# Graph network kernel: rework of the start-up phase (combined gate weights, edge keys, encoder copies, first normalisation order, weight-load semaphores)

A Trainium2 kernel in raw Bass, reviewed for correctness before it was run.

## The reference

~~~python
import numpy as np
import jax
import jax.numpy as jnp
def _softmax(x, axis=-1):
    return jax.nn.softmax(x, axis=axis)
def _gelu(x):
    return jax.nn.gelu(x, approximate=True)
def _silu(x):
    return jax.nn.silu(x)
def _sigmoid(x):
    return jax.nn.sigmoid(x)
def _layernorm(x, axis=-1, eps=1e-05):
    m = jnp.mean(x, axis=axis, keepdims=True)
    v = jnp.var(x, axis=axis, keepdims=True)
    return (x - m) / jnp.sqrt(v + eps)
def _scatter_add(tgt, idx, src, axis=0):
    return tgt.at[idx].add(src)
def _segment_sum(src, seg, n):
    return jax.ops.segment_sum(src, seg, n)
kernel_name = 'mk_gnn_preln_d2_gnn_r32_f0a046'
def setup_inputs(seed: int=0):
    np.random.seed(seed)
    _w = jnp.asarray
    def _rec_inputs():
        import jax
        import jax.numpy as jnp
        _gk = jax.random.key(seed)
        x = -0.000202 + 1 * jax.random.normal(jax.random.fold_in(_gk, 1), (3125, 128), jnp.float32)
        _s = jax.random.randint(jax.random.fold_in(_gk, 2), (25000,), 0, 3125, jnp.int32)
        _d = jax.random.randint(jax.random.fold_in(_gk, 3), (25000,), 0, 3125, jnp.int32)
        _loop = jnp.arange(3125, dtype=jnp.int32)
        src = jnp.concatenate([_s, _d, _loop])
        dst = jnp.concatenate([_d, _s, _loop])
        _o = jnp.argsort(dst, stable=True)
        src = src[_o]
        dst = dst[_o]
        return (x, src, dst)
    x, src, dst = _rec_inputs()
    def _L0_gnn_setup():
        import jax, jax.numpy as jnp
        import numpy as np
        N, E, F, H, L = (50000, 18750, 128, 128, 5)
        key = jax.random.key(seed)
        ks = jax.random.split(key, 16)
        s = 1.0 / np.sqrt(H)
        u = lambda k, shape: jax.random.uniform(k, shape, jnp.float32, -s, s)
        return {'x': jax.random.normal(ks[0], (N, F), jnp.float32), 'edge_index': jax.random.randint(ks[1], (2, E), 0, N, jnp.int64), 'enc_w1': u(ks[2], (H, F)), 'enc_b1': u(ks[3], (H,)), 'enc_w2': u(ks[4], (H, H)), 'enc_b2': u(ks[5], (H,)), 'conv_w': u(ks[6], (L, H, H)), 'gru_wih': u(ks[7], (3 * H, H)), 'gru_whh': u(ks[8], (3 * H, H)), 'gru_bih': u(ks[9], (3 * H,)), 'gru_bhh': u(ks[10], (3 * H,)), 'dec_w1': u(ks[11], (H, H)), 'dec_b1': u(ks[12], (H,)), 'dec_w2': u(ks[13], (F, H)), 'dec_b2': u(ks[14], (F,))}
    _L0_gnn_all = _L0_gnn_setup()
    _L0_gnn_in = {k: v for k, v in _L0_gnn_all.items() if k in ('enc_w1', 'enc_b1', 'enc_w2', 'enc_b2', 'conv_w', 'gru_wih', 'gru_whh', 'gru_bih', 'gru_bhh', 'dec_w1', 'dec_b1', 'dec_w2', 'dec_b2')}
    del _L0_gnn_all
    def _L1_gnn_setup():
        import jax, jax.numpy as jnp
        import numpy as np
        N_NODES = 50000
        def _norm_adj(num_nodes, edge_index):
            row, col = (edge_index[0], edge_index[1])
            loop = jnp.arange(num_nodes, dtype=edge_index.dtype)
            row = jnp.concatenate([row, loop])
            col = jnp.concatenate([col, loop])
            ones = jnp.ones(row.shape[0], dtype=jnp.float32)
            deg = jax.ops.segment_sum(ones, row, num_segments=num_nodes)
            dinv = jnp.clip(deg, 1.0) ** (-0.5)
            v = dinv[row] * dinv[col]
            return (row, col, v)
        def _spmm(row, col, v, x, num_nodes):
            return jax.ops.segment_sum(v[:, None] * x[col], row, num_segments=num_nodes)
        key = jax.random.key(seed)
        ks = jax.random.split(key, 6)
        in_dim, hidden_dim, out_dim = (128, 256, 128)
        n_edges = 25000
        x = jax.random.normal(ks[0], (N_NODES, in_dim), dtype=jnp.float32)
        edge_index = jax.random.randint(ks[1], (2, n_edges), 0, N_NODES, dtype=jnp.int32)
        W1 = jax.random.normal(ks[2], (hidden_dim, in_dim), dtype=jnp.float32) * (1.0 / np.sqrt(in_dim))
        b1 = jax.random.normal(ks[3], (hidden_dim,), dtype=jnp.float32) * 0.01
        W2 = jax.random.normal(ks[4], (out_dim, hidden_dim), dtype=jnp.float32) * (1.0 / np.sqrt(hidden_dim))
        b2 = jax.random.normal(ks[5], (out_dim,), dtype=jnp.float32) * 0.01
        return {'x': x, 'edge_index': edge_index, 'W1': W1, 'b1': b1, 'W2': W2, 'b2': b2}
    _L1_gnn_all = _L1_gnn_setup()
    _L1_gnn_in = {k: v for k, v in _L1_gnn_all.items() if k in ('W1', 'b1', 'W2', 'b2')}
    del _L1_gnn_all
    return {'x': x, 'src': src, 'dst': dst, 'L0_gnn_enc_w1': _L0_gnn_in['enc_w1'], 'L0_gnn_enc_b1': _L0_gnn_in['enc_b1'], 'L0_gnn_enc_w2': _L0_gnn_in['enc_w2'], 'L0_gnn_enc_b2': _L0_gnn_in['enc_b2'], 'L0_gnn_conv_w': _L0_gnn_in['conv_w'], 'L0_gnn_gru_wih': _L0_gnn_in['gru_wih'], 'L0_gnn_gru_whh': _L0_gnn_in['gru_whh'], 'L0_gnn_gru_bih': _L0_gnn_in['gru_bih'], 'L0_gnn_gru_bhh': _L0_gnn_in['gru_bhh'], 'L0_gnn_dec_w1': _L0_gnn_in['dec_w1'], 'L0_gnn_dec_b1': _L0_gnn_in['dec_b1'], 'L0_gnn_dec_w2': _L0_gnn_in['dec_w2'], 'L0_gnn_dec_b2': _L0_gnn_in['dec_b2'], 'L1_gnn_W1': _L1_gnn_in['W1'], 'L1_gnn_b1': _L1_gnn_in['b1'], 'L1_gnn_W2': _L1_gnn_in['W2'], 'L1_gnn_b2': _L1_gnn_in['b2']}
def reference(x, src, dst, L0_gnn_enc_w1, L0_gnn_enc_b1, L0_gnn_enc_w2, L0_gnn_enc_b2, L0_gnn_conv_w, L0_gnn_gru_wih, L0_gnn_gru_whh, L0_gnn_gru_bih, L0_gnn_gru_bhh, L0_gnn_dec_w1, L0_gnn_dec_b1, L0_gnn_dec_w2, L0_gnn_dec_b2, L1_gnn_W1, L1_gnn_b1, L1_gnn_W2, L1_gnn_b2):
    import jax
    import jax.numpy as jnp
    def _L0_gnn_ref(x, edge_index, enc_w1, enc_b1, enc_w2, enc_b2, conv_w, gru_wih, gru_whh, gru_bih, gru_bhh, dec_w1, dec_b1, dec_w2, dec_b2):
        import jax, jax.numpy as jnp
        import numpy as np
        N, E, F, H, L = (50000, 18750, 128, 128, 5)
        src, dst = (edge_index[0], edge_index[1])
        n_nodes = x.shape[0]
        h = jnp.maximum(x @ enc_w1.T + enc_b1, 0.0) @ enc_w2.T + enc_b2
        def step(h, w):
            m = h @ w
            agg = jax.ops.segment_sum(m[src], dst, num_segments=n_nodes)
            gi = agg @ gru_wih.T + gru_bih
            gh = h @ gru_whh.T + gru_bhh
            ir, iz, i_n = jnp.split(gi, 3, axis=1)
            hr, hz, h_n = jnp.split(gh, 3, axis=1)
            r = jax.nn.sigmoid(ir + hr)
            z = jax.nn.sigmoid(iz + hz)
            n = jnp.tanh(i_n + r * h_n)
            return ((1.0 - z) * n + z * h, None)
        h, _ = jax.lax.scan(step, h, conv_w)
        h = jnp.maximum(h, 0.0)
        out = jnp.maximum(h @ dec_w1.T + dec_b1, 0.0) @ dec_w2.T + dec_b2
        return jax.nn.sigmoid(out)
    def _L1_gnn_ref(x, edge_index, W1, b1, W2, b2):
        import jax, jax.numpy as jnp
        import numpy as np
        N_NODES = 50000
        def _norm_adj(num_nodes, edge_index):
            row, col = (edge_index[0], edge_index[1])
            loop = jnp.arange(num_nodes, dtype=edge_index.dtype)
            row = jnp.concatenate([row, loop])
            col = jnp.concatenate([col, loop])
            ones = jnp.ones(row.shape[0], dtype=jnp.float32)
            deg = jax.ops.segment_sum(ones, row, num_segments=num_nodes)
            dinv = jnp.clip(deg, 1.0) ** (-0.5)
            v = dinv[row] * dinv[col]
            return (row, col, v)
        def _spmm(row, col, v, x, num_nodes):
            return jax.ops.segment_sum(v[:, None] * x[col], row, num_segments=num_nodes)
        n = x.shape[0]
        row, col, v = _norm_adj(n, edge_index)
        h = _spmm(row, col, v, x, n)
        h = jax.nn.relu(h @ W1.T + b1)
        h = _spmm(row, col, v, h, n)
        return h @ W2.T + b2
    edge_index = jnp.stack([src, dst])
    h = jnp.maximum(_layernorm(x, axis=-1), 0.0)
    x = x + _L0_gnn_ref(h, edge_index, L0_gnn_enc_w1, L0_gnn_enc_b1, L0_gnn_enc_w2, L0_gnn_enc_b2, L0_gnn_conv_w, L0_gnn_gru_wih, L0_gnn_gru_whh, L0_gnn_gru_bih, L0_gnn_gru_bhh, L0_gnn_dec_w1, L0_gnn_dec_b1, L0_gnn_dec_w2, L0_gnn_dec_b2)
    h = jnp.maximum(_layernorm(x, axis=-1), 0.0)
    x = x + _L1_gnn_ref(h, edge_index, L1_gnn_W1, L1_gnn_b1, L1_gnn_W2, L1_gnn_b2)
    return x
_drawn_inputs = setup_inputs
def setup_inputs(seed=0):
    import zlib
    import numpy as np
    out = dict(_drawn_inputs(seed))
    spreads = {}
    factors = {'L0_gnn_enc_w1': 3.483,
     'L0_gnn_enc_b1': 5.794,
     'L0_gnn_enc_w2': 3.378,
     'L0_gnn_enc_b2': 8.987,
     'L0_gnn_conv_w': 3.669,
     'L0_gnn_gru_wih': 2.794,
     'L0_gnn_gru_whh': 21.931,
     'L0_gnn_gru_bih': 200.0,
     'L0_gnn_gru_bhh': 200.0,
     'L0_gnn_dec_b1': 8.0,
     'L0_gnn_dec_b2': 5.099,
     'L1_gnn_b1': 8.0,
     'L1_gnn_b2': 5.617}
    for name, (base, spread) in spreads.items():
        noise = np.random.default_rng([zlib.crc32(name.encode()), seed]).standard_normal(out[name].shape)
        drawn = base * np.exp(spread * noise) if base else spread * noise
        out[name] = jnp.asarray(drawn.astype(out[name].dtype))
    for name, factor in factors.items():
        out[name] = (out[name] * factor).astype(out[name].dtype)
    return out
~~~

## The kernel before

This version passed the check below.

Parts that the change does not touch are left out, as marked.

~~~python
import concourse.bass as bass
from concourse import mybir
from contextlib import ExitStack
def gnn_kernel(nc, x, src, dst, edges, row_ends, enc_w1T, enc_b1, enc_w2T, enc_b2, conv_wT, gru_wihT, gru_whhT,
               gru_bih, gru_bhh, dec_w1T, dec_b1, dec_w2T, dec_b2, l1_w1T, l1_b1, l1_w2T, l1_b2, out):
    F32, F16, BF16, I32 = mybir.dt.float32, mybir.dt.float16, mybir.dt.bfloat16, mybir.dt.int32
    FP8 = mybir.dt.float8e3
    ALU, ACT, AX = mybir.AluOpType, mybir.ActivationFunctionType, mybir.AxisListType
    N, F = x.shape
    E = src.shape[0]
    L = conv_wT.shape[0]
    G = 3 * F
    HID = l1_w1T.shape[1]
    P = 128
    GP = 125
    PM = GP // 16 * 16
    T = N // GP
    assert T * GP == N and (N + P - 1) // P == T
    FT = N // P
    LR = N - FT * P
    rows = lambda t: min(P, N - t * P)
    NG = (N + 2 * P - 1) // (2 * P)
    FG = N // (2 * P)
    TL = 2 * NG
    rows2 = lambda u: min(P, (N - 2 * P * (u // 2) - u % 2 + 1) // 2)
    nodes = lambda u, n0=0: slice(2 * P * (u // 2) + u % 2 - n0, 2 * P * (u // 2) + u % 2 - n0 + 2 * rows2(u) - 1, 2)
    SC = FT * P + 64
    assert LR <= 64 and FG * 2 == FT
    W = 5
    KW = 5
    PW = 128
    NW = N // W
    DP = N + 3
    assert NW * W == N and KW * PW >= NW
    RL = 5
    NR = E // RL
    assert NR * RL == E
    SL = 128
    NS = NR // GP
    assert NS * GP == NR
    J = 16
    GW = J // 2
    NBT = (NW + J - 1) // J
    BL = 4
    assert PW % J == 0
    groups = lambda b: [min(GW, NW - b * J - GW * g) for g in range(2) if NW - b * J - GW * g > 0]
    NGR = sum(len(groups(b)) for b in range(NBT))
    TOP = 4096.0
    assert TOP > KW * PW * W
    LIMIT = 1000.0
    MAGIC = 12582912.0
    TC = 4
    CH = [(t, min(TC, T - t)) for t in range(0, T, TC)]
    NC = len(CH)
    width = lambda c: min(TC * P, N - TC * P * c)
    CU = [(TC * c, min(TC, TL - TC * c)) for c in range(NC)]
    parts = lambda c: [(CU[c][0], CU[c][1], P)] if rows2(CU[c][0]) == P else [
        (u, 1, rows2(u)) for u in range(CU[c][0], CU[c][0] + CU[c][1])]
    NORMS = [(c, c + 1) for c in range(NC)]
    S0 = 64.0
    S1 = 1024.0
    scale_dram = nc.dram_tensor("scale_scratch", (T, 128), F32, kind="Internal").ap()
    comb_dram = nc.dram_tensor("comb_scratch", (L, F, G), F32, kind="Internal").ap()
    ctx = ExitStack()
    with ctx:
        def sb(name, shape, dt):
            return ctx.enter_context(nc.sbuf_tensor(name, shape, dt))
        def sem(name):
            return ctx.enter_context(nc.semaphore(name))
# ... lines 70 to 80 left out
        AT = sb("AT", [128, T * DP + 256 * NG - DP], FP8)
        CT = sb("CT", [128, NG * SC * 2], FP8)
        HT = sb("HT", [128, N], F32)
# ... lines 84 to 86 left out
        CTP = CT[:, :].bitcast(BF16).rearrange("p (g s) -> p g s", g=NG)
        CTL = sb("CTL", [128, SC], FP8)
        junk = CTL[:, 0:N]
        tail16 = H16[:, 0, TL - 1, 0, :]
        VP = sb("VP", [128, F], F16)
        ZP = sb("ZP", [128, F], F16)
# ... lines 93 to 124 left out
        PSA = ctx.enter_context(nc.psum_tensor("PSA", [128, 8, 512], F32))
        PS = [PSA[:, i, :] for i in range(8)]
# ... lines 127 to 183 left out
        STARTED = len(TILES)
        EARLY = 3
        OUT = late([P, TL, F], F32)
# ... lines 187 to 200 left out
        EC = E // T
# ... lines 202 to 208 left out
        AGG, RB, ZB, NB, IB, TB, CB = (0, 1), 2, 3, 4, 5, 6, 7
        AHEAD = 4
        ENC = 2
        KEYS_AT = {4: 1, 10: 2, 16: 3, 23: 4}
        assert all(b + 1 < k * (PW // J) for b, k in KEYS_AT.items())
        PART = {16: (0, 4), 18: (0, 5), 20: (0, 6)}
        PART.update({8 + 2 * g: (0, g) for g in range(4)})
        PART.update({17: (1, 0), 19: (1, 1)})
        PART.update({19 + g: (1, g) for g in range(2, NC)})
        PART.update({26 + g: (2, g) for g in range(NC)})
        PART.update({33 + g: (3, g) for g in range(NC)})
        COMB = [18 + l for l in range(L)]
        assert max(PART) < NBT and len(PART) == AHEAD * NC
        EA, EB, EC2 = 6, 1, 7
        agg_bank = lambda q: PS[(0, TB, 1, CB)[q] if q < AHEAD else AGG[q % 2]]
        filled = lambda w: 2 * ((w + J * W - 1) // (J * W))
        samples_loaded = sem("samples_loaded")
        row_ends_loaded = sem("row_ends_loaded"); samples_converted = sem("samples_converted")
        steps_set = sem("steps_set"); window_starts = sem("window_starts")
        compares_ready = sem("compares_ready"); samples_counted = sem("samples_counted")
        rows_found = sem("rows_found")
        edges_gathered = [sem(f"edges_gathered{k}") for k in range(KW)]
        keys_ready = sem("keys_ready"); keys_transposed = sem("keys_transposed")
        keys_copied = sem("keys_copied"); onehot_iotas = sem("onehot_iotas")
        onehots_ready = sem("onehots_ready"); windows_counted = sem("windows_counted")
        window_bank_free = sem("window_bank_free")
        ident_set = sem("ident_set"); gate_biases = sem("gate_biases")
        mhalf_set = sem("mhalf_set"); weights_loaded = sem("weights_loaded"); encoder_loaded = sem("encoder_loaded")
        weights2_loaded = sem("weights2_loaded"); x_loaded = [sem("x_loaded0"), sem("x_loaded1")]; x_reloaded = sem("x_reloaded")
        late_ones_set = sem("late_ones_set")
        variances_ready = sem("variances_ready"); roots_ready = sem("roots_ready")
        shifts_ready = sem("shifts_ready"); tile_normalized = sem("tile_normalized"); scales2_ready = sem("scales2_ready")
        x_transposed = sem("x_transposed"); x_copied = sem("x_copied"); enc1_product = sem("enc1_product")
        enc1_relu = sem("enc1_relu"); enc2_product = sem("enc2_product"); state_encoded = sem("state_encoded")
        encoded_transposed = sem("encoded_transposed")
        encoded_hi = sem("encoded_hi"); encoded_lo = sem("encoded_lo")
        comb_product = sem("comb_product"); comb_copied = sem("comb_copied"); comb_stored = sem("comb_stored")
# ... lines 246 to 291 left out
        def general_vector(dve):
# ... lines 293 to 297 left out
            def norm(k):
                for t in range(T):
                    link(nc.vector.bn_stats(stat[0:GP, 0, :], gX[:, t, :]))
                    link(nc.vector.bn_aggr(mv[0:GP, t, :], stat[0:GP, 0, :]))
                nc.vector.tensor_scalar(mv[0:GP, 0:T, 1], mv[0:GP, 0:T, 1], 1e-5, None, ALU.add).then_inc(gvariances_ready, 1)
                dve.wait_ge(groots_ready, k + 1)
                nc.vector.scalar_tensor_tensor(lnb[0:GP, 0:T], mv[0:GP, 0:T, 0], -1.0, lnsc[0:GP, 0:T], ALU.mult, ALU.mult
# ... lines 305 to 325 left out
            with dve.Fori(0, L) as l:
# ... lines 327 to 331 left out
                for c, (t0, nt) in enumerate(CH):
                    w = nt * GP
                    H = gH[:, t0 * GP:t0 * GP + w]
                    dve.wait_ge(greset_update, l * NC + (c + 1))
                    nc.vector.scalar_tensor_tensor(rS[:, 0:w], PS[NB][:, 0:w], bias[:, B_HN:B_HN + 1], rS[:, 0:w],
                                                   ALU.add, ALU.mult).then_inc(gnew_input, 1)
                    dve.wait_ge(gnew_input, l * (2 * NC) + (2 * c + 1))
                    nc.vector.tensor_tensor(rS[:, 0:w], PS[IB][:, 0:w], rS[:, 0:w], ALU.add).then_inc(gnew_input, 1)
# ... lines 340 to 380 left out
        def general_tensor(pe):
# ... lines 382 to 398 left out
            with pe.Fori(0, L) as l:
                pe.wait_ge(glayer_weights, l * 16 + 16)
                pe.wait_ge(gsum_ready, l * 2 + 2)
                for c, (t0, nt) in enumerate(CH):
                    w = nt * GP
                    H, A = gH[:, t0 * GP:t0 * GP + w], gA[:, t0 * GP:t0 * GP + w]
# ... lines 405 to 445 left out
        def general_scalar(act):
            def normalized(k):
# ... lines 448 to 453 left out
                for c, (t0, nt) in enumerate(CH):
                    act.wait_ge(gnormal_transposed, k * NC + c + 1)
                    nc.scalar.activation(gB[:, t0 * GP:(t0 + nt) * GP], PS[TB][:, 0:nt * GP], ACT.Copy).then_inc(gnormal_copied, 1)
            normalized(0)
            for c, (t0, nt) in enumerate(CH):
# ... lines 459 to 489 left out
        def _(sp):
            dsts = dst.rearrange("(p a b) -> p a b", p=GP, a=NS)
            sp.dma_start(samp_i[0:PM], dsts[0:PM]).then_inc(samples_loaded, 16)
            sp.dma_start(samp_i[PM:GP], dsts[PM:GP]).then_inc(samples_loaded, 16)
            t1 = CH[2][0]
            x_tiles = x[0:FT * P, :].rearrange("(t p) f -> p t f", p=P)
            sp.dma_start(X32[:, 0:t1, :], x_tiles[:, 0:t1, :]).then_inc(x_loaded[0], 16)
            sp.wait_ge(edges_gathered[0], 16)
            sp.dma_start(X32[:, t1:FT, :], x_tiles[:, t1:FT, :]).then_inc(x_loaded[1], 16)
            for p0, p1 in ((0, LR // 16 * 16), (LR // 16 * 16, LR)):
                sp.dma_start(X32[p0:p1, FT, :], x[FT * P + p0:FT * P + p1, :]).then_inc(x_loaded[1], 16)
            for d, v in ((convT, conv_wT.rearrange("l k m -> k l m")), (wih, gru_wihT), (whh[:, :], gru_whhT),
                         (bias[:, 6:7], dec_b1), (bias[:, 7:9], l1_b1), (bias[:, 9:12], gru_bih), (bias[:, 12:15], gru_bhh),
                         (dec1[:, :], dec_w1T), (dec2[:, :], dec_w2T), (dec2b[:, :], dec_b2.to_broadcast([128, F]))):
                sp.dma_start(d, v).then_inc(weights_loaded, 16)
            sp.wait_ge(comb_copied, L)
            sp.dma_start(comb_dram.rearrange("l k m -> k l m"), combS).then_inc(comb_stored, 16)
            sp.wait_ge(comb_stored, 16)
            for l in range(2):
                sp.dma_start(comb[:, l, :], comb_dram[l, :, :]).then_inc(comb_loaded[l], 16)
            sp.wait_ge(window_bank_free, NGR)
# ... lines 511 to 549 left out
            for (p0, p1), (u0, u1), (n0, n1) in node_pairs(NC - 1):
                sp.dma_start(X32[p0:p1, u0:u1, :], x[n0:n1, :].rearrange("(i r) f -> i r f", r=u1 - u0)
                             ).then_inc(x_reloaded, 16)
            def packed(tile, halves, done):
                for r in range(2):
                    k = rows2(TL - 2 + r)
# ... lines 556 to 610 left out
        def _(pool):
# ... lines 612 to 615 left out
            pool.iota(wtop_p, [[-W * PW, KW]], base=int(TOP), channel_multiplier=-W,
                      allow_small_or_imprecise_dtypes=True).then_inc(window_starts, 1)
            pool.memset(steps, float(RL)).then_inc(steps_set, 1)
            pool.memset(last_start, float(E - SL)).then_inc(steps_set, 1)
            pool.memset(mhalf[:, :], -0.5).then_inc(mhalf_set, 1)
            pool.memset(ident[:, :], 0.0).then_inc(ident_set, 1)
            pool.wait_ge(ident_set, 1)
# ... lines 623 to 629 left out
            for k in range(KW):
                pool.wait_ge(rows_found, k + 1)
                pool.indirect_dma_start(out=Gt[:, k, :, :].rearrange("p s h -> p (s h)"), out_offset=None, in_=edges[:, :],
                                        in_offset=bass.IndirectOffsetOnAxis(ap=idx[:, k:k + 1], axis=0)
                                        ).then_inc(edges_gathered[k], 16)
            pool.wait_ge(mhalf_set, 1)
            for n, (c0, c1) in enumerate(NORMS):
                t0, t1 = CH[c0][0], CH[c1 - 1][0] + CH[c1 - 1][1]
# ... lines 638 to 654 left out
            def low_half(c):
                pool.wait_ge(input2_hi_early, c + 1) if c < EARLY else pool.wait_ge(input2_hi, c + 1 - EARLY)
                for u0, nu, k in parts(c):
                    last = pool.tensor_tensor(V16[0:k, u0:u0 + nu, 1, :], hidden2(k, u0, nu),
# ... lines 659 to 679 left out
        def _(dve):
# ... lines 681 to 688 left out
            for w0, w1 in ((0, PW), (PW, KW * PW)):
                link(nc.vector.tensor_scalar(full[:, w0:w1], wtop[:, w0:w1], ends[0:GP, 1:2], None, ALU.is_lt))
                nc.vector.scalar_tensor_tensor(part[:, w0:w1], wtop[:, w0:w1], ends[0:GP, 0:1], full[:, w0:w1],
                                               ALU.is_lt, ALU.subtract).then_inc(compares_ready, 1)
            dve.wait_ge(window_starts, 4)
            dve.wait_ge(steps_set, 2)
            for k in range(KW):
# ... lines 696 to 699 left out
                nc.vector.scalar_tensor_tensor(idx[:, k:k + 1], found[:, NS:NS + 1], cnt[:, k:k + 1], last_start, ALU.add, ALU.min
                                               ).then_inc(rows_found, 1)
            def norm_stats(t0, t1, of):
                for t in range(t0, t1):
# ... lines 704 to 707 left out
                link(last)
            def first_norm(n):
                c0, c1 = NORMS[n]
                dve.wait_ge(x_loaded[0], 16) if n < 2 else dve.wait_ge(x_loaded[1], 48)
                for t0, nt in CH[c0:c1]:
                    norm_stats(t0, t0 + nt, rows)
                t0, t1 = CH[c0][0], CH[c1 - 1][0] + CH[c1 - 1][1]
                nc.vector.tensor_scalar(mv[0:P, t0:t1, 1], mv[0:P, t0:t1, 1], 1e-5, None, ALU.add).then_inc(variances_ready, 1)
            def keys(k):
                dve.wait_ge(edges_gathered[k], 16)
                sr, ds = Gt[:, k, :, 0], Gt[:, k, :, 1]
                t_, p_, k_ = tf[:, k, :], pf[:, k, :], kf[:, k, :]
                nc.vector.tensor_scalar(k_, ds, wstart1[:, k:k + 1], None, ALU.subtract)
                link(nc.vector.tensor_scalar(t_, sr, -(P - 1) / 2.0, 1.0 / P, ALU.add, ALU.mult))
                link(nc.vector.tensor_scalar(t_, t_, MAGIC, MAGIC, ALU.add, ALU.subtract))
                nc.vector.scalar_tensor_tensor(p_, t_, -float(P), sr, ALU.mult, ALU.add)
                link(nc.vector.scalar_tensor_tensor(t_, t_, float(W), k_, ALU.mult, ALU.add))
                link(nc.vector.scalar_tensor_tensor(t_, k_, 1.0, t_, ALU.is_ge, ALU.mult))
                nc.vector.scalar_tensor_tensor(k_, k_, float(W), t_, ALU.is_le, ALU.mult).then_inc(keys_ready, 1)
            def onehots(b):
                if b % (PW // J) == 0:
                    dve.wait_ge(keys_copied, b // (PW // J) + 1)
                if b >= BL:
                    dve.wait_ge(windows_counted, 2 * (b - BL + 1))
                for oh, io, v, n_ in ((ohP[b % BL], iotaP, pT, 128), (ohK[b % BL], iotaK, kT, W * T)):
                    pairs = v[:, b * J:(b + 1) * J].rearrange("p (a b) -> p a b", b=2)
                    last = nc.vector.tensor_tensor(oh, io.unsqueeze(1).to_broadcast([SL, GW, n_, 2]),
                                                   pairs.unsqueeze(2).to_broadcast([SL, GW, n_, 2]), ALU.is_equal)
                last.then_inc(onehots_ready, 1)
            def shifts(s):
                t0, nt = CH[s]
                dve.wait_ge(roots_ready, s + 1)
                nc.vector.scalar_tensor_tensor(lnb[:, t0:t0 + nt], mv[:, t0:t0 + nt, 0], -1.0, lnsc[:, t0:t0 + nt],
                                               ALU.mult, ALU.mult).then_inc(shifts_ready, 1)
            def copied(s):
                w = width(s)
                dve.wait_ge(x_transposed, s + 1)
                if s >= 1:
                    dve.wait_ge(enc1_product, s)
                nc.vector.tensor_copy(aggS[:, 0:w], PS[EA][:, 0:w]).then_inc(x_copied, 1)
            def low_encoded(s):
                t0, nt = CH[s]
                k = rows(t0)
                dve.wait_ge(encoded_hi, s + 1)
                nc.vector.scalar_tensor_tensor(
                    H16[0:k, 0, t0:t0 + nt, 1, :], PS[EB][0:k, 0:nt * F].rearrange("p (t f) -> p t f", t=nt), S0,
                    H16[0:k, 0, t0:t0 + nt, 0, :], ALU.mult, ALU.subtract).then_inc(encoded_lo, 1)
            dve.wait_ge(small_set, 1)
            keys(0)
            first_norm(0)
            dve.wait_ge(onehot_iotas, 1)
            for b in range(NBT):
                onehots(b)
                if b in KEYS_AT:
                    keys(KEYS_AT[b])
                if b % 2 == 0 and b // 2 + 1 < NC:
                    first_norm(b // 2 + 1)
                off = b - ENC
                if off >= -2 and off % 2 == 0 and (off + 2) // 2 < NC:
                    shifts((off + 2) // 2)
                if off >= 1 and off % 2 == 1 and (off - 1) // 2 < NC:
                    copied((off - 1) // 2)
                if off >= 5 and off % 2 == 1 and (off - 5) // 2 < NC:
                    low_encoded((off - 5) // 2)
            def decoder_bias(c):
                dve.wait_ge(dec2_product, c + 1)
                for u0, nu, k in parts(c):
                    j = u0 - CU[c][0]
                    y = yS[0:k, j * F:(j + nu) * F].rearrange("p (t f) -> p t f", t=nu)
                    last = nc.vector.tensor_tensor(y, PS[CB][0:k, j * F:(j + nu) * F].rearrange("p (t f) -> p t f", t=nu),
                                                   dec2b[0:k, :].unsqueeze(1).to_broadcast([k, nu, F]), ALU.add)
# ... lines 779 to 792 left out
            def norm_scales(c):
# ... lines 794 to 797 left out
                nc.vector.scalar_tensor_tensor(lnb[0:P, t0:t0 + nt], mv[0:P, t0:t0 + nt, 0], -1.0, sc,
                                               ALU.mult, ALU.mult).then_inc(scales2_ready, 1)
            def degrees():
                dve.wait_ge(degree_summed, T)
# ... lines 802 to 845 left out
            def decoded_tail():
                for c in range(NC + 2):
                    if c < NC:
# ... lines 849 to 853 left out
                        nc.vector.scalar_tensor_tensor(aggS[:, 0:w], PS[SUM1[c % 3]][:, 0:w], 1.0 / S1,
                                                       dinvB[:, n0:n0 + w], ALU.mult, ALU.mult).then_inc(sum1_scaled, 1)
                    if c >= 2:
                        t0, nt = CU[c - 2]
# ... lines 858 to 866 left out
                link(nc.vector.tensor_reduce(chk[0:P, 2:3], Z16[:, :, 0, :], AX.XY, ALU.max, apply_absolute_value=True))
                nc.vector.tensor_scalar(chk[0:P, 2:3], chk[0:P, 2:3], LIMIT * S0, None, ALU.is_gt).then_inc(check_ready, 1)
                dve.wait_ge(check_summed, 1)
                nc.vector.tensor_scalar(flag_f[:, 0:1], PS[RB][0:1, 0:1], float(E), None, ALU.not_equal)
# ... lines 871 to 874 left out
                for u in range(2 * FG):
# ... lines 876 to 879 left out
                    nc.vector.scalar_tensor_tensor(OUT[:, u, :], bank[:, F:2 * F], dinvO[:, u:u + 1], OUT[:, u, :],
                                                   ALU.mult, ALU.add).then_inc(output_ready, 1)
                    if u == FG - 1:
                        dve.wait_ge(sum2_transposed, 1)
                        for j in range(2):
                            k = rows2(2 * FG + j)
                            last = nc.vector.scalar_tensor_tensor(
                                OUT[0:k, 2 * FG + j, :], PS[IB][0:k, j * F:j * F + F], dinvU[0:k, 2 * FG + j:2 * FG + j + 1],
                                X32[0:k, 2 * FG + j, :], ALU.mult, ALU.add)
                        last.then_inc(last_output_ready, 1)
            dve.wait_ge(weights_loaded, 10 * 16)
            nc.vector.tensor_tensor(bias[:, 0:2], bias[:, 9:11], bias[:, 12:14], ALU.add)
            nc.vector.tensor_copy(bias[:, 2:3], bias[:, 14:15])
            nc.vector.tensor_copy(bias[:, 3:4], bias[:, 11:12]).then_inc(gate_biases, 1)
            link(nc.vector.memset(chk[:, :], 0.0))
            dve.wait_ge(encoded_lo, NC)
            link(nc.vector.tensor_reduce(chk[:, 1:2], HT[:, :], AX.X, ALU.max, apply_absolute_value=True))
            link(nc.vector.tensor_scalar(chk[:, 1:2], chk[:, 1:2], LIMIT, None, ALU.is_gt))
            def new_gate_input(q, c):
                w = width(c)
                dve.wait_ge(hidden_product, q + 1)
                dve.wait_ge(reset_gate, q + 1)
                nc.vector.scalar_tensor_tensor(rS[:, 0:w], PS[NB][:, 0:w], bias[:, B_HN:B_HN + 1],
                                               rS[:, 0:w], ALU.add, ALU.mult).then_inc(reset_hidden, 1)
                dve.wait_ge(reset_hidden, q + 1)
                dve.wait_ge(input_product, q + 1)
                nc.vector.tensor_tensor(rS[:, 0:w], PS[IB][:, 0:w], rS[:, 0:w], ALU.add).then_inc(new_input, 1)
            def new_state(q, c):
                n0, w = CH[c][0] * P, width(c)
                H = HT[:, n0:n0 + w]
# ... lines 910 to 917 left out
            def state_low(q, c):
                n0, w = CH[c][0] * P, width(c)
                hi, lo = (S16[:, 0, 0:w], S16[:, 1, 0:w]) if c < NC - 1 else (tail16[:, 0:LR], tail16[:, 64:64 + LR])
                dve.wait_ge(state_hi, q + 1)
                nc.vector.scalar_tensor_tensor(lo, HT[:, n0:n0 + w], S0, hi, ALU.mult, ALU.subtract).then_inc(state_lo, 1)
            for l in range(L - 1):
                for c in range(NC + 2):
# ... lines 925 to 972 left out
        def _(pe):
            pe.wait_ge(window_starts, 4)
            pe.wait_ge(samples_converted, 1)
            for k in range(KW):
                pe.wait_ge(compares_ready, 1 if k == 0 else 2)
                nc.tensor.matmul(PS[k][0:PW, 0:NS + 1], part[:, k * PW:(k + 1) * PW], samp,
                                 start=True, stop=True).then_inc(samples_counted, 1)
            def transposed_keys(k):
                if k == 0:
                    pe.wait_ge(ident_set, 2)
                else:
                    pe.wait_ge(state_encoded, (1, 4, NC, NC)[k - 1])
                if k == KW - 1:
                    pe.wait_ge(comb_copied, L)
                pe.wait_ge(keys_ready, k + 1)
                for h, v in enumerate((pf, kf)):
                    last = nc.tensor.transpose(PS[EC2][0:SL, h * PW:(h + 1) * PW], v[:, k, :], ident[0:PW, 0:PW])
                last.then_inc(keys_transposed, 1)
            def windows(b):
                pe.wait_ge(onehots_ready, b + 1)
                for g, gw in enumerate(groups(b)):
                    n = 2 * b + g
                    if n >= 2:
                        pe.wait_ge(window_bank_free, n - 1)
                    for w in range(gw):
                        j = GW * g + w
                        last = nc.tensor.matmul(PS[2 + 2 * g + w // 4][:, (w % 4) * 128:(w % 4) * 128 + W * T],
                                                ohP[b % BL][:, j // 2, :, j % 2], ohK[b % BL][:, j // 2, :, j % 2],
                                                start=True, stop=True)
                    last.then_inc(windows_counted, 1)
            def combine(l):
                pe.wait_ge(weights_loaded, 10 * 16)
                pe.wait_ge(state_encoded, NC)
                pe.wait_ge(keys_copied, 4)
                if l >= 1:
                    pe.wait_ge(comb_copied, l)
                nc.tensor.matmul(PS[EC2][:, 0:G], convT[:, l, :], wih, start=True, stop=True).then_inc(comb_product, 1)
            def encoder(off):
                s, w = off // 2, width(min(off // 2, NC - 1))
                if off % 2 == 0 and s < NC:
                    t0, nt = CH[s]
                    pe.wait_ge(tile_normalized, s + 1)
                    if s >= 1:
                        pe.wait_ge(enc1_relu, s)
                    k = rows(t0)
                    for j in range(nt):
                        last = nc.tensor.transpose(PS[EA][:, j * P:j * P + k], X32[0:k, t0 + j, :], ident[0:k, 0:k])
                    last.then_inc(x_transposed, 1)
                if off % 2 == 0 and s >= 1:
                    w1 = width(s - 1)
                    pe.wait_ge(enc1_relu, s)
                    if s >= 2:
                        pe.wait_ge(state_encoded, s - 1)
                    pe.wait_ge(keys_copied, 1 + sum(k < off + ENC for k in KEYS_AT))
                    nc.tensor.matmul(PS[EC2][:, 0:w1], enc2, rS[:, 0:w1], start=True, stop=True).then_inc(enc2_product, 1)
                if off % 2 == 1 and s < NC:
                    pe.wait_ge(x_copied, s + 1)
                    if s == 0:
                        pe.wait_ge(encoder_loaded, 4 * 16)
                    nc.tensor.matmul(PS[EA][:, 0:w], enc1, aggS[:, 0:w], start=True, stop=True).then_inc(enc1_product, 1)
                if off % 2 == 1 and s >= 1:
                    t0, nt = CH[s - 1]
                    pe.wait_ge(state_encoded, s)
                    if s >= 2:
                        pe.wait_ge(encoded_lo, s - 1)
# ... lines 1038 to 1041 left out
                    last.then_inc(encoded_transposed, 1)
            def aggregate(bank, w, n0, l, ready=None, between=None):
                for t in range(T):
                    if between is not None and t % TC == 0:
# ... lines 1046 to 1053 left out
            def gates(l, q, c):
                n0, w = CH[c][0] * P, width(c)
                H = HT[:, n0:n0 + w]
                cl = comb[:, l % 2, :]
                pe.wait_ge(reset_gate, q) if q else pe.wait_ge(window_bank_free, NGR)
                nc.tensor.matmul(PS[RB][:, 0:w], whh[:, 0:F], H, start=True, stop=False)
                pe.wait_ge(update_gate, q) if q else pe.wait_ge(window_bank_free, NGR)
                nc.tensor.matmul(PS[ZB][:, 0:w], whh[:, F:2 * F], H, start=True, stop=False)
                pe.wait_ge(reset_hidden, q) if q else pe.wait_ge(window_bank_free, NGR)
                nc.tensor.matmul(PS[NB][:, 0:w], whh[:, 2 * F:G], H, start=True, stop=True).then_inc(hidden_product, 1)
                pe.wait_ge(sum_copied, q + 1)
                if c == 0:
                    pe.wait_ge(comb_loaded[l % 2], 16 * (l // 2 + 1))
                nc.tensor.matmul(PS[RB][:, 0:w], cl[:, 0:F], aggS[:, 0:w], start=False, stop=True).then_inc(reset_product, 1)
                nc.tensor.matmul(PS[ZB][:, 0:w], cl[:, F:2 * F], aggS[:, 0:w], start=False, stop=True).then_inc(update_product, 1)
                pe.wait_ge(new_input, q) if q else None
                nc.tensor.matmul(PS[IB][:, 0:w], cl[:, 2 * F:G], aggS[:, 0:w], start=True, stop=True).then_inc(input_product, 1)
            def decode1(c):
                n0, w = CH[c][0] * P, width(c)
# ... lines 1073 to 1098 left out
                        pe.wait_ge(tail_doubled, 32)
                return step
            def aggregate_part(q, g):
                pe.wait_ge(encoded_lo, g + 1)
                t0, nt = CH[g]
                n0, w = CH[q][0] * P, width(q)
                if g == 0:
                    pe.wait_ge(window_bank_free, filled(n0 + w))
                if g == 0 and q == 0:
                    pe.wait_ge(rows_found, KW)
                if g == 0 and q == 1:
                    pe.wait_ge(enc1_relu, NC)
                if g == 0 and q == 2:
                    pe.wait_ge(encoded_lo, NC)
                if g == 0 and q == 3:
                    pe.wait_ge(keys_copied, KW)
                for t in range(t0, t0 + nt):
                    for h in range(2):
                        last = nc.tensor.matmul(agg_bank(q)[:, 0:w], H16[:, 0, t, h, :], AT3[:, t, n0:n0 + w],
# ... lines 1118 to 1164 left out
            def project(c):
# ... lines 1166 to 1175 left out
                last.then_inc(project_product, 1)
            def partial_sum(bank, c, halves, g, ready=None):
                n0, w = CH[c][0] * P, width(c)
                if ready is not None:
                    pe.wait_ge(ready, g + 1)
                for u in range(TC * g, TC * g + TC):
                    for h in range(2):
                        nc.tensor.matmul(PS[bank][:, 0:w], halves[:, u, h, :], CT2[:, u // 2, n0:n0 + w, u % 2],
                                         start=(u == 0 and h == 0), stop=False)
            def last_pairs_sum(bank, c, tile, done):
                n0, w = CH[c][0] * P, width(c)
                nc.tensor.matmul(PS[bank][:, 0:w], tile[:, :], CTL[:, n0:n0 + w], start=False, stop=True).then_inc(done, 1)
            pe.wait_ge(sum_copied, L * NC - 1)
            pe.wait_ge(columns_moved, 16 * T)
# ... lines 1190 to 1282 left out
        def _(act):
# ... lines 1284 to 1318 left out
            def windows(b):
                for g, gw in enumerate(groups(b)):
# ... lines 1321 to 1323 left out
                    nc.scalar.activation(
                        AT3[0:P, :, w0 * W:(w0 + gw) * W].rearrange("p t (w d) -> p t w d", w=gw),
                        counts[:, 0:gw, 0:W * T].rearrange("p w (t d) -> p t w d", t=T),
                        ACT.Copy, saturate=False).then_inc(window_bank_free, 1)
            def copied_keys(k):
                act.wait_ge(keys_transposed, k + 1)
                nc.scalar.activation(pkT[:, :, k * PW:(k + 1) * PW],
                                     PS[EC2][0:SL, 0:2 * PW].rearrange("p (h w) -> p h w", h=2), ACT.Copy
                                     ).then_inc(keys_copied, 1)
            def normalized(s):
                t0, nt = CH[s]
# ... lines 1335 to 1340 left out
            def encoder(off):
                s = off // 2
                if off % 2 == 1 and s < NC:
                    w = width(s)
                    act.wait_ge(enc1_product, s + 1)
                    if s == 0:
                        act.wait_ge(encoder_loaded, 4 * 16)
                    else:
                        act.wait_ge(enc2_product, s)
                    nc.scalar.activation(rS[:, 0:w], PS[EA][:, 0:w], ACT.Relu, bias=bias[:, B_E1:B_E1 + 1]
                                         ).then_inc(enc1_relu, 1)
                if off % 2 == 0 and s >= 1:
                    n0, w = CH[s - 1][0] * P, width(s - 1)
                    act.wait_ge(enc2_product, s)
                    nc.scalar.activation(HT[:, n0:n0 + w], PS[EC2][:, 0:w], ACT.Identity, bias=bias[:, B_E2:B_E2 + 1]
                                         ).then_inc(state_encoded, 1)
                if off % 2 == 1 and s >= 1:
                    t0, nt = CH[s - 1]
                    k = rows(t0)
                    act.wait_ge(encoded_transposed, s)
                    if s == NC:
                        act.wait_ge(tail_cleared, 1)
                    nc.scalar.activation(H16[0:k, 0, t0:t0 + nt, 0, :],
                                         PS[EB][0:k, 0:nt * F].rearrange("p (t f) -> p t f", t=nt),
                                         ACT.Copy, scale=S0).then_inc(encoded_hi, 1)
            def aggregated(q):
                w = width(q % NC)
                act.wait_ge(sum_ready, q + 1)
                if q >= 1:
                    act.wait_ge(input_product, q)
                nc.scalar.activation(aggS[:, 0:w], agg_bank(q)[:, 0:w], ACT.Copy, scale=1.0 / S0).then_inc(sum_copied, 1)
            def sigmoids(q, c):
                w = width(c)
# ... lines 1374 to 1385 left out
            act.dma_start(ends_i, row_ends).then_inc(row_ends_loaded, 16)
            act.wait_ge(mhalf_set, 1)
            nc.scalar.activation(flag_f[0:1, 0:1], mhalf[0:1, 0:1], ACT.Copy)
            for d, v in ((enc1, enc_w1T), (enc2, enc_w2T), (bias[:, 4:5], enc_b1), (bias[:, 5:6], enc_b2)):
                act.dma_start(d, v).then_inc(encoder_loaded, 16)
            act.wait_ge(samples_loaded, 32)
            nc.scalar.activation(samp[:, 0:NS], samp_i[:, :, 0], ACT.Copy, bias=TOP, scale=-1.0).then_inc(samples_converted, 1)
            copied_keys(0)
            for b in range(NBT):
                windows(b)
                if b % 2 == 1 and b // 2 < NC:
                    normalized(b // 2)
                if b - 1 in KEYS_AT:
                    copied_keys(KEYS_AT[b - 1])
                if 0 <= b - ENC < 2 * (NC + 1):
                    encoder(b - ENC)
                if b in COMB:
                    act.wait_ge(comb_product, COMB.index(b) + 1)
                    nc.scalar.activation(combS[:, COMB.index(b), :], PS[EC2][:, 0:G], ACT.Copy).then_inc(comb_copied, 1)
                if b == max(t for t in PART if PART[t][0] == 0) + 1:
                    aggregated(0)
            act.wait_ge(mhalf_set, 1)
            nc.scalar.activation(flag_f[0:1, 0:1], mhalf[0:1, 0:1], ACT.Sigmoid)
            act.wait_ge(gate_biases, 1)
            for l in range(L):
                for c in range(NC + 2 if l < L - 1 else NC):
                    q = l * NC + c
                    if c < NC:
# ... lines 1414 to 1425 left out
                    if c >= 2 and l < L - 1:
# ... lines 1427 to 1434 left out
                        nc.scalar.activation(S16[:, 0, 0:wb] if c - 2 < NC - 1 else tail16[:, 0:LR], HT[:, n0:n0 + wb],
                                             ACT.Copy, scale=S0).then_inc(state_hi, 1)
                    if 1 <= c <= NC:
                        new_gates(q, c - 1)
# ... lines 1439 to 1484 left out
_IN = ['x', 'src', 'dst', 'edges', 'row_ends', 'enc_w1T', 'enc_b1', 'enc_w2T', 'enc_b2', 'conv_wT', 'gru_wihT', 'gru_whhT',
       'gru_bih', 'gru_bhh', 'dec_w1T', 'dec_b1', 'dec_w2T', 'dec_b2', 'l1_w1T', 'l1_b1', 'l1_w2T', 'l1_b2']
def layout(inputs):
# ... lines 1488 to 1494 left out
    H = g('gru_whh').shape[1]
# ... lines 1496 to 1508 left out
def kernel(**inputs):
# ... lines 1510 to 1515 left out
    args = [nc.dram_tensor(f"in_{n}", arrays[n].shape, mybir.dt.from_np(arrays[n].dtype),
                           kind="ExternalInput").ap() for n in _IN]
    out = nc.dram_tensor("out", inputs['x'].shape, mybir.dt.float32, kind="ExternalOutput").ap()
# ... lines 1519 to 1522 left out
~~~

## The change

The change shortens the phase that builds the adjacency while the encoder runs. The five combined products `conv_w × gru_wih` move from batches 18–22 to batches 3–7, into the idle bank `PS[0]`, and their two operands get their own semaphore `combined_loaded`. The vector engine is relieved: the source tile index comes from one integer shift in place of float rounding, the encoder's PSUM-to-SBUF copy goes to the scalar engine, and the first two normalisations run around the wait for the first gathered edges.

~~~diff
--- before.py
+++ after.py
@@ -47,9 +47,8 @@
     NGR = sum(len(groups(b)) for b in range(NBT))
     TOP = 4096.0
     assert TOP > KW * PW * W
     LIMIT = 1000.0
-    MAGIC = 12582912.0
     TC = 4
     CH = [(t, min(TC, T - t)) for t in range(0, T, TC)]
     NC = len(CH)
     width = lambda c: min(TC * P, N - TC * P * c)
@@ -216,9 +215,9 @@
         PART.update({17: (1, 0), 19: (1, 1)})
         PART.update({19 + g: (1, g) for g in range(2, NC)})
         PART.update({26 + g: (2, g) for g in range(NC)})
         PART.update({33 + g: (3, g) for g in range(NC)})
-        COMB = [18 + l for l in range(L)]
+        COMB = [3 + l for l in range(L)]
         assert max(PART) < NBT and len(PART) == AHEAD * NC
         EA, EB, EC2 = 6, 1, 7
         agg_bank = lambda q: PS[(0, TB, 1, CB)[q] if q < AHEAD else AGG[q % 2]]
         filled = lambda w: 2 * ((w + J * W - 1) // (J * W))
@@ -232,9 +231,9 @@
         keys_copied = sem("keys_copied"); onehot_iotas = sem("onehot_iotas")
         onehots_ready = sem("onehots_ready"); windows_counted = sem("windows_counted")
         window_bank_free = sem("window_bank_free")
         ident_set = sem("ident_set"); gate_biases = sem("gate_biases")
-        mhalf_set = sem("mhalf_set"); weights_loaded = sem("weights_loaded"); encoder_loaded = sem("encoder_loaded")
+        mhalf_set = sem("mhalf_set"); weights_loaded = sem("weights_loaded"); combined_loaded = sem("combined_loaded"); encoder_loaded = sem("encoder_loaded")
         weights2_loaded = sem("weights2_loaded"); x_loaded = [sem("x_loaded0"), sem("x_loaded1")]; x_reloaded = sem("x_reloaded")
         late_ones_set = sem("late_ones_set")
         variances_ready = sem("variances_ready"); roots_ready = sem("roots_ready")
         shifts_ready = sem("shifts_ready"); tile_normalized = sem("tile_normalized"); scales2_ready = sem("scales2_ready")
@@ -497,9 +496,11 @@
             sp.wait_ge(edges_gathered[0], 16)
             sp.dma_start(X32[:, t1:FT, :], x_tiles[:, t1:FT, :]).then_inc(x_loaded[1], 16)
             for p0, p1 in ((0, LR // 16 * 16), (LR // 16 * 16, LR)):
                 sp.dma_start(X32[p0:p1, FT, :], x[FT * P + p0:FT * P + p1, :]).then_inc(x_loaded[1], 16)
-            for d, v in ((convT, conv_wT.rearrange("l k m -> k l m")), (wih, gru_wihT), (whh[:, :], gru_whhT),
+            for d, v in ((convT, conv_wT.rearrange("l k m -> k l m")), (wih, gru_wihT)):
+                sp.dma_start(d, v).then_inc(combined_loaded, 16)
+            for d, v in ((whh[:, :], gru_whhT),
                          (bias[:, 6:7], dec_b1), (bias[:, 7:9], l1_b1), (bias[:, 9:12], gru_bih), (bias[:, 12:15], gru_bhh),
                          (dec1[:, :], dec_w1T), (dec2[:, :], dec_w2T), (dec2b[:, :], dec_b2.to_broadcast([128, F]))):
                 sp.dma_start(d, v).then_inc(weights_loaded, 16)
             sp.wait_ge(comb_copied, L)
@@ -716,13 +717,13 @@
             def keys(k):
                 dve.wait_ge(edges_gathered[k], 16)
                 sr, ds = Gt[:, k, :, 0], Gt[:, k, :, 1]
                 t_, p_, k_ = tf[:, k, :], pf[:, k, :], kf[:, k, :]
-                nc.vector.tensor_scalar(k_, ds, wstart1[:, k:k + 1], None, ALU.subtract)
-                link(nc.vector.tensor_scalar(t_, sr, -(P - 1) / 2.0, 1.0 / P, ALU.add, ALU.mult))
-                link(nc.vector.tensor_scalar(t_, t_, MAGIC, MAGIC, ALU.add, ALU.subtract))
-                nc.vector.scalar_tensor_tensor(p_, t_, -float(P), sr, ALU.mult, ALU.add)
-                link(nc.vector.scalar_tensor_tensor(t_, t_, float(W), k_, ALU.mult, ALU.add))
+                tile = t_.bitcast(I32)
+                nc.vector.tensor_scalar(tile, sr, P.bit_length() - 1, None, ALU.logical_shift_right)
+                link(nc.vector.tensor_scalar(k_, ds, wstart1[:, k:k + 1], None, ALU.subtract))
+                nc.vector.scalar_tensor_tensor(p_, tile, -float(P), sr, ALU.mult, ALU.add)
+                link(nc.vector.scalar_tensor_tensor(t_, tile, float(W), k_, ALU.mult, ALU.add))
                 link(nc.vector.scalar_tensor_tensor(t_, k_, 1.0, t_, ALU.is_ge, ALU.mult))
                 nc.vector.scalar_tensor_tensor(k_, k_, float(W), t_, ALU.is_le, ALU.mult).then_inc(keys_ready, 1)
             def onehots(b):
                 if b % (PW // J) == 0:
@@ -738,36 +739,29 @@
                 t0, nt = CH[s]
                 dve.wait_ge(roots_ready, s + 1)
                 nc.vector.scalar_tensor_tensor(lnb[:, t0:t0 + nt], mv[:, t0:t0 + nt, 0], -1.0, lnsc[:, t0:t0 + nt],
                                                ALU.mult, ALU.mult).then_inc(shifts_ready, 1)
-            def copied(s):
-                w = width(s)
-                dve.wait_ge(x_transposed, s + 1)
-                if s >= 1:
-                    dve.wait_ge(enc1_product, s)
-                nc.vector.tensor_copy(aggS[:, 0:w], PS[EA][:, 0:w]).then_inc(x_copied, 1)
             def low_encoded(s):
                 t0, nt = CH[s]
                 k = rows(t0)
                 dve.wait_ge(encoded_hi, s + 1)
                 nc.vector.scalar_tensor_tensor(
                     H16[0:k, 0, t0:t0 + nt, 1, :], PS[EB][0:k, 0:nt * F].rearrange("p (t f) -> p t f", t=nt), S0,
                     H16[0:k, 0, t0:t0 + nt, 0, :], ALU.mult, ALU.subtract).then_inc(encoded_lo, 1)
             dve.wait_ge(small_set, 1)
+            first_norm(0)
             keys(0)
-            first_norm(0)
+            first_norm(1)
             dve.wait_ge(onehot_iotas, 1)
             for b in range(NBT):
                 onehots(b)
                 if b in KEYS_AT:
                     keys(KEYS_AT[b])
-                if b % 2 == 0 and b // 2 + 1 < NC:
+                if b % 2 == 0 and 2 <= b // 2 + 1 < NC:
                     first_norm(b // 2 + 1)
                 off = b - ENC
                 if off >= -2 and off % 2 == 0 and (off + 2) // 2 < NC:
                     shifts((off + 2) // 2)
-                if off >= 1 and off % 2 == 1 and (off - 1) // 2 < NC:
-                    copied((off - 1) // 2)
                 if off >= 5 and off % 2 == 1 and (off - 5) // 2 < NC:
                     low_encoded((off - 5) // 2)
             def decoder_bias(c):
                 dve.wait_ge(dec2_product, c + 1)
@@ -886,9 +880,9 @@
                             last = nc.vector.scalar_tensor_tensor(
                                 OUT[0:k, 2 * FG + j, :], PS[IB][0:k, j * F:j * F + F], dinvU[0:k, 2 * FG + j:2 * FG + j + 1],
                                 X32[0:k, 2 * FG + j, :], ALU.mult, ALU.add)
                         last.then_inc(last_output_ready, 1)
-            dve.wait_ge(weights_loaded, 10 * 16)
+            dve.wait_ge(weights_loaded, 8 * 16)
             nc.vector.tensor_tensor(bias[:, 0:2], bias[:, 9:11], bias[:, 12:14], ALU.add)
             nc.vector.tensor_copy(bias[:, 2:3], bias[:, 14:15])
             nc.vector.tensor_copy(bias[:, 3:4], bias[:, 11:12]).then_inc(gate_biases, 1)
             link(nc.vector.memset(chk[:, :], 0.0))
@@ -981,10 +975,8 @@
                 if k == 0:
                     pe.wait_ge(ident_set, 2)
                 else:
                     pe.wait_ge(state_encoded, (1, 4, NC, NC)[k - 1])
-                if k == KW - 1:
-                    pe.wait_ge(comb_copied, L)
                 pe.wait_ge(keys_ready, k + 1)
                 for h, v in enumerate((pf, kf)):
                     last = nc.tensor.transpose(PS[EC2][0:SL, h * PW:(h + 1) * PW], v[:, k, :], ident[0:PW, 0:PW])
                 last.then_inc(keys_transposed, 1)
@@ -1000,14 +992,11 @@
                                                 ohP[b % BL][:, j // 2, :, j % 2], ohK[b % BL][:, j // 2, :, j % 2],
                                                 start=True, stop=True)
                     last.then_inc(windows_counted, 1)
             def combine(l):
-                pe.wait_ge(weights_loaded, 10 * 16)
-                pe.wait_ge(state_encoded, NC)
-                pe.wait_ge(keys_copied, 4)
-                if l >= 1:
-                    pe.wait_ge(comb_copied, l)
-                nc.tensor.matmul(PS[EC2][:, 0:G], convT[:, l, :], wih, start=True, stop=True).then_inc(comb_product, 1)
+                pe.wait_ge(combined_loaded, 2 * 16)
+                pe.wait_ge(comb_copied, l) if l else pe.wait_ge(rows_found, 1)
+                nc.tensor.matmul(PS[0][:, 0:G], convT[:, l, :], wih, start=True, stop=True).then_inc(comb_product, 1)
             def encoder(off):
                 s, w = off // 2, width(min(off // 2, NC - 1))
                 if off % 2 == 0 and s < NC:
                     t0, nt = CH[s]
@@ -1104,9 +1093,9 @@
                 n0, w = CH[q][0] * P, width(q)
                 if g == 0:
                     pe.wait_ge(window_bank_free, filled(n0 + w))
                 if g == 0 and q == 0:
-                    pe.wait_ge(rows_found, KW)
+                    pe.wait_ge(comb_copied, L)
                 if g == 0 and q == 1:
                     pe.wait_ge(enc1_relu, NC)
                 if g == 0 and q == 2:
                     pe.wait_ge(encoded_lo, NC)
@@ -1353,8 +1342,14 @@
                     n0, w = CH[s - 1][0] * P, width(s - 1)
                     act.wait_ge(enc2_product, s)
                     nc.scalar.activation(HT[:, n0:n0 + w], PS[EC2][:, 0:w], ACT.Identity, bias=bias[:, B_E2:B_E2 + 1]
                                          ).then_inc(state_encoded, 1)
+                if off % 2 == 0 and s < NC:
+                    w = width(s)
+                    act.wait_ge(x_transposed, s + 1)
+                    if s >= 1:
+                        act.wait_ge(enc1_product, s)
+                    nc.scalar.activation(aggS[:, 0:w], PS[EA][:, 0:w], ACT.Copy).then_inc(x_copied, 1)
                 if off % 2 == 1 and s >= 1:
                     t0, nt = CH[s - 1]
                     k = rows(t0)
                     act.wait_ge(encoded_transposed, s)
@@ -1400,9 +1395,9 @@
                 if 0 <= b - ENC < 2 * (NC + 1):
                     encoder(b - ENC)
                 if b in COMB:
                     act.wait_ge(comb_product, COMB.index(b) + 1)
-                    nc.scalar.activation(combS[:, COMB.index(b), :], PS[EC2][:, 0:G], ACT.Copy).then_inc(comb_copied, 1)
+                    nc.scalar.activation(combS[:, COMB.index(b), :], PS[0][:, 0:G], ACT.Copy).then_inc(comb_copied, 1)
                 if b == max(t for t in PART if PART[t][0] == 0) + 1:
                     aggregated(0)
             act.wait_ge(mhalf_set, 1)
             nc.scalar.activation(flag_f[0:1, 0:1], mhalf[0:1, 0:1], ACT.Sigmoid)
~~~

## The check

The check is the build for the chip, then a run in the instruction-level simulator with its race detector on. The run must end, and the outputs must be finite and agree with the reference within bounds. The ways it can end:

A. it passes
B. a data race: two accesses to the same memory (SBUF, PSUM or DRAM) that nothing orders, a PSUM bank conflict among them
C. a semaphore race: a wait that different increments can meet, or an increment or clear that is not ordered with a wait and can change what the wait sees
D. deadlock or hang: instructions wait on each other for ever, whether the build finds the cycle, the simulator stops, or the run times out
E. NaN or inf turns up in an output or on the way
F. wrong values: finite, but they differ from the reference by more than the check allows
G. a read of memory that was never written or still holds another tile's data, or an access out of bounds
H. the build refuses the kernel: no space, an operand or instruction that the hardware rules do not allow, or a check of the builder such as low-precision accumulation
I. the chip stops the program with an error

## The review, before the run

Sizes: N=3125, T=25, NC=7, NBT=40, L=5, NGR=79. `COMB` is now batches 3–7. `PART` first touches `PS[0]` at batch 8.

**Weight loads (least trusted).** The old list of ten DMAs on `weights_loaded` is now two on `combined_loaded` (`convT`, `wih`) and eight on `weights_loaded`. The counts agree: 2*16 in `combine`, 8*16 on the vector engine. `whh` is among the eight.

The tensor engine reads `whh` in `gates`. It used to learn that `whh` had landed from `pe.wait_ge(weights_loaded, 10 * 16)` in `combine`. That wait is now `pe.wait_ge(combined_loaded, 2 * 16)`, and `gates` gains none.

For q=0 the first three matmuls of `gates` read `whh[:, 0:F]`, `whh[:, F:2 * F]` and `whh[:, 2 * F:G]` behind `pe.wait_ge(window_bank_free, NGR)` only. Each indirect path fails:
- `window_bank_free` 79 is incremented by the scalar engine's `windows(39)`, before its `act.wait_ge(gate_biases, 1)`.
- `onehots_ready` and `encoded_lo` come from the vector engine before its own `weights_loaded` wait.
- `sum_copied` 1 comes from `aggregated(0)` at batch 21. It and `comb_loaded` are waited for only after the `whh` matmuls.
- `reset_hidden` and `new_input` need `hidden_product` first.

`combined_loaded` does not help. Its DMAs are issued before `whh`, and the Trainium skill's "DMA: Bandwidth & Descriptors" says that one queue does not order completions; an earlier transfer's semaphore does not show that a later one's data landed. In time `whh` surely lands long before batch 40, so values would be right, but nothing orders the write and the read. A wait in the omitted tensor-engine lines could still close this, for instance on `gate_biases`.

**`PS[0]`.** The sample count is read before `rows_found` 1, which `combine(0)` awaits. Later products wait for `comb_copied` l. `aggregate_part(0, 0)` at batch 8 waits for `comb_copied` 5, issued at batch 7. Safe.

**`PS[EC2]`.** `transposed_keys(4)` loses its `comb_copied` wait, and with `pe.wait_ge(keys_copied, 4)` in the old `combine` goes the explicit order after `copied_keys(3)`. By batch 24 the tensor engine has waited for window copies of batch 22 or later, and the scalar engine issues those after `copied_keys(3)` at batch 17. Safe with in-order completion, on which the key code's `link` idiom already relies.

**Dropped `rows_found` KW.** Banks 1–4 are reused after `onehots_ready`, which follows all row searches on the vector engine. Safe.

**Encoder copy.** `aggS` is written after `x_transposed` s+1 and `enc1_product` s, and read after `x_copied` s+1. `PS[EA]` alternates transpose, copy, product, relu, each step under a semaphore. Within an even step the tensor engine posts `x_transposed` and then `enc2_product`; the scalar engine needs both from that same batch and nothing later. No cycle. Seven increments meet seven waits.

**Normalisation order.** `first_norm(0)` and `(1)` need only `x_loaded[0]`, which covers tiles 0–7. Chunks 2–6 follow at b=2,4,…,10, so `variances_ready` reaches 7. The x load that feeds them does not depend on keys.

**Keys.** `P.bit_length() - 1` is 7. If `Gt` is int32, as the integer edge inputs suggest, `sr >> 7` is the exact floor, and `tile * -128 + sr` is exact in fp32. The later `link` on `k_` also covers `tile`. The in-place write of `t_` over `tile` uses the same element addresses. The declaration of `Gt` is not shown.

**Earlier `combS` and `comb` writes.** They now happen during the encoder. An overlap with an early tile would also be a race, but the allocations are not shown.

Chances: A 20, B 69, C 1, D 2, E 1, F 3, G 1, H 3, I 0 (percent).

Forecast: B.

## The result

The version failed with a data race.

~~~text
RaceCondition: Single-core race (core 0)
READ(whh) without proper synchronization with prior op WRITE(whh) that updates weights_loaded to 16, but this READ only waited on weights_loaded >= 0. The prior op is SDMA packets on HWDGE queue of SP (qSPDynamicHW) engines 0,1,2,3,4,5,6,7,8,9,10,11,12,13,14,15 (#7 on engine 0).
Prior Instruction I-61 :  SP DMACopy out=[dt.float32@whh_set:[[384, 128], [1, 384]]] in=[dt.float32@in_gru_whhT_set:[[384, 128], [1, 384]]] queue=qSPDynamicHW mode=Copy oob_is_err=True cce_op=AluOpType.bypass single_packet=False ant_dge_precooked=True  update:S[weights_loaded]+=16
Current Instruction I-3571 :  PE Matmult wait:S[window_bank_free]>=79 out=[dt.float32@PSA_set+1024:[[4096, 128], [1, 512]]] in=[dt.float32@HT_set:[[3125, 128], [1, 512]], dt.float32@whh_set:[[384, 128], [1, 128]]] start_tensor_calc=True stop_tensor_calc=False tile_size=(128, 128) tile_position=(0, 0) 
~~~

## The repair

A later version passed the same check. Against the failing version:

~~~diff
--- before.py
+++ after.py
@@ -1038,18 +1038,20 @@
                     for h in range(2 if t < FT or l == 0 else 1):
                         last = nc.tensor.matmul(bank[:, 0:w], H16[:, l % 2, t, h, :], AT3[:, t, n0:n0 + w],
                                                 start=(t == 0 and h == 0),
                                                 stop=(t == T - 1 and (h == 1 or l > 0)))
                 return last
             def gates(l, q, c):
                 n0, w = CH[c][0] * P, width(c)
                 H = HT[:, n0:n0 + w]
                 cl = comb[:, l % 2, :]
+                if q == 0:
+                    pe.wait_ge(weights_loaded, 8 * 16)
                 pe.wait_ge(reset_gate, q) if q else pe.wait_ge(window_bank_free, NGR)
                 nc.tensor.matmul(PS[RB][:, 0:w], whh[:, 0:F], H, start=True, stop=False)
                 pe.wait_ge(update_gate, q) if q else pe.wait_ge(window_bank_free, NGR)
                 nc.tensor.matmul(PS[ZB][:, 0:w], whh[:, F:2 * F], H, start=True, stop=False)
                 pe.wait_ge(reset_hidden, q) if q else pe.wait_ge(window_bank_free, NGR)
                 nc.tensor.matmul(PS[NB][:, 0:w], whh[:, 2 * F:G], H, start=True, stop=True).then_inc(hidden_product, 1)
                 pe.wait_ge(sum_copied, q + 1)
                 if c == 0:
                     pe.wait_ge(comb_loaded[l % 2], 16 * (l // 2 + 1))
~~~

## Why

The fault is a wait that did two jobs and was replaced for only one of them. Before the change, `combine` began with `pe.wait_ge(weights_loaded, 10 * 16)`. That count covered all ten weight transfers, so it told the tensor engine that `convT` and `wih` had landed, and also `whh`. `combine` ran before `gates`, so `gates` needed no wait of its own for `whh`.

The change moved `convT` and `wih` to `combined_loaded` and rewrote the wait as `pe.wait_ge(combined_loaded, 2 * 16)`. The `whh` transfer stayed on `weights_loaded`, now as the first of eight. The only replacement shown for the old count is the vector engine's `dve.wait_ge(weights_loaded, 8 * 16)`.

The message fits line by line. The prior instruction is the SP copy from `in_gru_whhT` to `whh`, which "updates weights_loaded to 16": the first of the eight. The reader is a PE matmul with `wait:S[window_bank_free]>=79`. With NW = 625 and J = 16 there are 40 batches, 39 with two groups and the last with one, so NGR is 79.

That wait belongs to the q = 0 arm of `gates`. The output `PSA_set+1024` is bank 2 at 512 words a bank, which is `RB`, with start set and stop clear. So this is the first call's `nc.tensor.matmul(PS[RB][:, 0:w], whh[:, 0:F], H, start=True, stop=False)`. The checker found that the reader had waited only for `weights_loaded >= 0`.

No indirect path helps. The 79th `window_bank_free` comes from the scalar engine's batch loop, which stands in code before its `act.wait_ge(gate_biases, 1)`. `gate_biases` comes from the vector engine after its `weights_loaded` wait, so the chain from the transfer starts too late for this matmul.

The next two matmuls of the same call, on `ZB` and `NB`, read `whh` under the same single wait and are equally unordered. From q = 1 on, `pe.wait_ge(reset_gate, q)` is met, as the names suggest though the lines are left out, by the scalar engine's `sigmoids`, which run after `gate_biases`, so those reads appear to be ordered through the vector engine.

The repair adds two lines at the head of `gates`: `if q == 0:` and `pe.wait_ge(weights_loaded, 8 * 16)`. They stand before all three matmuls, and later calls follow on the same engine. The wait asks for the full 128. That matters because eight transfers share the semaphore, and the Trainium skill's "DMA: Bandwidth & Descriptors" says that a partial count over several transfers in flight does not show which of them has landed.

This is a cure, since the reader now waits for the write itself. It cannot close a cycle: SP issues the eight transfers before its `sp.wait_ge(comb_copied, L)`, so they depend on nothing that `gates` produces.

The repair has no other lines, and the repaired version passed. The integer shift in `keys`, the encoder copy on the scalar engine, the early products in `PS[0]` and the dropped bank waits therefore had no part in this failure and raised nothing once it was gone.

The evidence does not settle whether `whh` had in fact landed when the matmul read it in the failing run. The message reports missing order and gives no times or values.

## On a chip

The race is real on a chip: nothing makes the tensor engine wait for `whh`, so a late transfer would feed stale weights into the first chunk's gates without an error. The code issues that transfer early and reads it only after all 40 batches, so harm may be rare; no chip run is shown. That the full count of the completion semaphore proves the data has landed rests on the skill page "DMA: Bandwidth & Descriptors".

## The review in hindsight

The review named the cause and chose the right letter. The deciding step was to ask what else the old wait in `combine` had guarded: "The tensor engine reads `whh` in `gates`. It used to learn that `whh` had landed from `pe.wait_ge(weights_loaded, 10 * 16)` in `combine`." It then tried other routes to the same order in the printed lines, among them `window_bank_free`, `onehots_ready`, `sum_copied` and `comb_loaded`, and closed each from the code; it left open only a wait in the omitted tensor-engine lines, for instance on `gate_biases`. It also rejected `combined_loaded` as a stand-in, although those transfers are issued earlier on the same queue.

One claim goes too far: "In time `whh` surely lands long before batch 40, so values would be right". No line or timing shown proves that; the order of issue only makes it likely. The doubts kept about the `combS` and `comb` allocations and the dtype of `Gt` turned out to be harmless, since the repaired version passes with both untouched.

## What to carry to other kernels

When one semaphore is split into two, or a wait is narrowed, list every buffer that the old count covered and find, for each engine that reads it, the wait that now orders that read. A wait in one function can be the only guard for a read in a later function on the same engine. Neither another engine's wait, unless a semaphore chain carries it to the reader, nor an earlier transfer on the same DMA queue replaces it. Where several transfers in flight together share a semaphore, wait for their full total.
